# A change to a kernel

A Trainium2 kernel in Tile for eight cores. Each change is traced through the code before it is run; then its result is given, and at the end why.

## The inputs

From the reference program:

~~~python
kernel_name = 'mk_adaln_d1_jaxref_r8_d9799a'
~~~

The reference program's inputs, by name, type and shape, before any split over the cores:

~~~text
L0_attn_x: bfloat16 [8, 512, 128]
L0_attn_Wq: bfloat16 [128, 1024]
L0_attn_Wk: bfloat16 [128, 1024]
L0_attn_Wv: bfloat16 [128, 1024]
L0_attn_Wo: bfloat16 [1024, 128]
L0_attn_rel_emb: bfloat16 [32, 16]
L0_ffn_gate_w: bfloat16 [2, 128]
L0_ffn_w1: bfloat16 [2, 128, 512]
L0_ffn_b1: bfloat16 [2, 512]
L0_ffn_w2: bfloat16 [2, 512, 128]
L0_ffn_b2: bfloat16 [2, 128]
L0_ffn_sw1: bfloat16 [128, 512]
L0_ffn_sb1: bfloat16 [512]
L0_ffn_sw2: bfloat16 [512, 128]
L0_ffn_sb2: bfloat16 [128]
L0_c: bfloat16 [8, 128]
L0_wmod: bfloat16 [128, 768]
~~~

## The kernel

This version passes the check below.

~~~python
import numpy as np
import ml_dtypes
from concourse import mybir
import concourse.bass as bass
from concourse.kernels.custom_comms.mesh import tile_mesh_allgather_device
BF = mybir.dt.bfloat16
HF = mybir.dt.float16
F32 = mybir.dt.float32
AF = mybir.ActivationFunctionType
ALU = mybir.AluOpType
AX = mybir.AxisListType
BUCKET_STARTS = [0, 1, 2, 3, 4, 5, 6, 7, 8, 12, 16, 23, 32, 46, 64, 91]
ALPHA = 3.5
POOL_STEPS = (0, 1, 3, 5, 9, 11, 13)
SHARED_STEPS = (10, 12, 14)
def input_shard_spec():
    b = ("core_a", "core_b", "hbm")
    return {"L0_attn_x": (b, None, None), "L0_c": (b, None)}
def _bucket(d):
    n = -d
    base = 16 if n < 0 else 0
    n = abs(n)
    return base + sum(1 for s in BUCKET_STARTS[1:] if n >= s)
def kernel(tc, ins, outs):
    nc = tc.nc
    x_d, c_d = ins["L0_attn_x"], ins["L0_c"]
    out_d = outs[0]
    groups = [list(range(8))]
    E = mybir.EngineType
    oh = np.zeros((32, 512 + 128), np.float32)
    for i in range(511):
        oh[_bucket(255 - i), i] += 1.0
        oh[15, i] -= 1.0
    oh[31, 512:] += 1.0
    oh[15, 512:] -= 1.0
    oh_d = nc.inline_tensor(oh.astype(ml_dtypes.bfloat16), name="oh_tab")
    eye = np.eye(128, dtype=np.float32)
    rev = np.kron(np.eye(2), np.eye(64)[::-1])
    idh_d = nc.inline_tensor(np.concatenate([eye, rev], 1).astype(np.float16), name="idh_tab")
    idb_d = nc.inline_tensor(eye.astype(ml_dtypes.bfloat16), name="idb_tab")
    with tc.sbuf_pool(name="const", bufs=1) as cp, tc.sbuf_pool(name="work", bufs=2) as wp, \
            tc.psum_pool(name="ps", bufs=1) as ps, tc.manual_schedule(engines={E.PE, E.Activation, E.DVE, E.Pool, E.SP}):
        def mm(out, lhsT, rhs, start, stop, **kw):
            return nc.tensor.matmul(out, lhsT, rhs, start=start, stop=stop, **kw)
        def misc(shape, dtype=F32):
            return ps.tile(shape, dtype, name="m", tag="m", bufs=4)
        def big(shape=(128, 1024), dtype=F32):
            return ps.tile(list(shape), dtype, name="S", tag="S", bufs=2)
        x = cp.tile([128, 2, 2, 128], BF, name="x")
        ccol = cp.tile([128, 1], BF, name="ccol")
        idhr = cp.tile([128, 256], HF, name="idhr")
        idh = idhr[:, 0:128]
        wmod = cp.tile([128, 6, 128], BF, name="wmod")
        wk = cp.tile([128, 1024], BF, name="wk")
        wq = cp.tile([128, 1024], BF, name="wq")
        wv = cp.tile([128, 1024], BF, name="wv")
        idb = cp.tile([128, 128], BF, name="idb")
        rel = cp.tile([32, 16], BF, name="rel")
        oht = cp.tile([32, 640], BF, name="oht")
        rows = cp.tile([14, 128], BF, name="rows")
        nc.sync.dma_start(out=x[:], in_=x_d[0].rearrange("(h p b) d -> p h b d", p=128, b=2))
        nc.sync.dma_start(out=ccol[:], in_=c_d.rearrange("o d -> d o"))
        nc.gpsimd.dma_start(out=rel[:], in_=ins["L0_attn_rel_emb"][:, :])
        nc.gpsimd.dma_start(out=oht[:], in_=oh_d[:, :])
        wmod_d = ins["L0_wmod"].rearrange("k (s d) -> k s d", s=6)
        nc.sync.dma_start(out=wmod[:, 0:2, :], in_=wmod_d[:, 0:2, :])
        nc.sync.dma_start(out=idhr[:], in_=idh_d[:, :])
        nc.sync.dma_start(out=wk[:], in_=ins["L0_attn_Wk"][:, :])
        nc.sync.dma_start(out=wq[:], in_=ins["L0_attn_Wq"][:, :])
        nc.sync.dma_start(out=wv[:], in_=ins["L0_attn_Wv"][:, :])
        nc.sync.dma_start(out=wmod[:, 2:6, :], in_=wmod_d[:, 2:6, :])
        nc.sync.dma_start(out=idb[:], in_=idb_d[:, :])
        b1z = cp.tile([128, 1536], BF, name="b1z")
        wsrc = cp.tile([128, 512], BF, name="wsrc")
        nc.vector.memset(wsrc[:], 0.0)
        epsc = cp.tile([128, 1], F32, name="epsc")
        nc.vector.memset(epsc[:], 1e-5)
        tiny = cp.tile([128, 1], F32, name="tiny")
        nc.vector.memset(tiny[:], 1e-30)
        nc.scalar.preload_act_table_set("natural_log_exp_and_others")
        ones = cp.tile([128, 128], BF, name="ones")
        nc.gpsimd.memset(ones[:], 1.0)
        v = cp.tile([128, 4, 16, 65], HF, name="v")
        nc.gpsimd.memset(v[:, :, :, 64:65], 1.0)
        nc.gpsimd.memset(b1z[:], 0.0)
        nc.gpsimd.dma_start(out=b1z[0:1, 0:1024], in_=ins["L0_ffn_b1"].rearrange("(o e) h -> o (e h)", o=1))
        nc.gpsimd.dma_start(out=b1z[0:1, 1024:1536], in_=ins["L0_ffn_sb1"].rearrange("(o h) -> o h", o=1))
        nc.gpsimd.dma_start(out=rows[0:8, :], in_=ins["L0_ffn_b1"].rearrange("e (c p) -> (e c) p", p=128))
        nc.gpsimd.dma_start(out=rows[8:12, :], in_=ins["L0_ffn_sb1"].rearrange("(c p) -> c p", p=128))
        nc.gpsimd.dma_start(out=rows[12:14, :], in_=ins["L0_ffn_gate_w"][:, :])
        ones2 = cp.tile([128, 256], BF, name="ones2")
        nc.gpsimd.memset(ones2[:], 1.0)
        wps_ = [big()]
        def warm(n, w=512):
            for _ in range(n):
                mm(wps_[0][:, 0:w], wsrc[:, 0:128], wsrc[:, 0:w], True, True)
        def ln_stats(blocks, tag):
            n = len(blocks)
            st = wp.tile([128, n, 6], F32, name="st" + tag)
            mv = wp.tile([128, n, 2], F32, name="mv" + tag)
            for i, b in enumerate(blocks):
                nc.vector.bn_stats(st[:, i, :], b)
            for i, b in enumerate(blocks):
                nc.vector.bn_aggr(mv[:, i, :], st[:, i, :])
            return mv
        def ln_rstd(mv, n, tag):
            lv = wp.tile([128, n, 1], F32, name="lv" + tag)
            nc.scalar.activation(lv[:], mv[:, :, 1:2], AF.Ln, bias=epsc[:])
            rs = wp.tile([128, n, 1], F32, name="rs" + tag)
            nc.scalar.activation(rs[:], lv[:], AF.Exp, scale=-0.5)
            return rs
        en = cp.tile([128, 1], F32, name="en")
        sg = cp.tile([128, 1], F32, name="sg")
        shl = cp.tile([128, 2], BF, name="shl")
        xn = cp.tile([128, 4, 128], HF, name="xn")
        modc = cp.tile([128, 2], F32, name="modc")
        modd = cp.tile([128, 2], F32, name="modd")
        ca1, sa, cb1, sb = (t[:, j:j + 1] for t in (modc, modd) for j in range(2))
        hT = cp.tile([128, 512], HF, name="hT")
        def xnorm(eng, h, b, mv, rs):
            eng.tensor_scalar(xn[:, 2 * h + b, :], x[:, h, b, :], mv[:, b, 0:1], rs[:, b, :], ALU.subtract, ALU.mult)
        hTr = cp.tile([128, 512], HF, name="hTr")
        hp_ = {}
        def hperm(h, rev):
            t = hp_[h, rev] = misc([128, 2, 128])
            for b in range(2):
                mm(t[:, b ^ rev, :], xn[:, 2 * h + b, :], idhr[:, rev * 128:rev * 128 + 128], True, True)
        def hmod(h, rev):
            dst = (hTr if rev else hT)[:, h * 256:(h + 1) * 256].rearrange("k (p b) -> k b p", b=2)
            if rev:
                nc.scalar.activation(dst, hp_[h, rev][:], AF.Identity, bias=sa, scale=ca1)
            else:
                nc.vector.tensor_scalar(dst, hp_[h, rev][:], ca1, sa, ALU.mult, ALU.add)
        sq = cp.tile([128, 2, 8, 8], F32, name="sq")
        sqr = cp.tile([128, 16], BF, name="sqr")
        def squares(i):
            w = (wk, wq)[i]
            nc.scalar.activation(sq[:, i], w[:].rearrange("k (p s f) -> k p s f", p=8, f=16)[:, :, :, 0], AF.Square)
        def modulation(t_p, sc, sh):
            for j, sl in enumerate((sc, sh)):
                for i in range(2):
                    mm(t_p[:, j:j + 1], wmod[:, sl, :], shl[:, i:i + 1], i == 0, i == 1)
        def modulation_copy(t, t_p):
            nc.vector.tensor_scalar(t[:, 0:1], t_p[:, 0:1], 1.0, None, ALU.add)
            nc.vector.tensor_copy(t[:, 1:2], t_p[:, 1:2])
        K = {}
        warm(6)
        modc_p = misc([128, 2])
        L_p = misc([16, 512])
        ss_p = misc([128, 32])
        nc.scalar.activation(en[:], ccol[:], AF.Exp, scale=-1.0)
        mv0 = ln_stats([x[:, 0, b, :] for b in range(2)], "1")
        nc.vector.tensor_scalar(en[:], en[:], 1.0, None, ALU.add)
        nc.vector.reciprocal(sg[:], en[:])
        nc.vector.tensor_tensor(shl[:, 0:1], sg[:], ccol[:], ALU.mult)
        nc.vector.scalar_tensor_tensor(shl[:, 1:2], ccol[:], sg[:], shl[:, 0:1], ALU.mult, ALU.subtract)
        rs0 = ln_rstd(mv0, 2, "1")
        mm(L_p[:, 0:511], rel[:], oht[:, 0:511], True, True)
        mm(ss_p[:, 16:32], oht[:, 512:640], rel[:], True, True)
        EL = cp.tile([16, 512], BF, name="EL")
        nc.scalar.activation(EL[:, 0:511], L_p[:, 0:511], AF.Exp)
        mv1 = ln_stats([x[:, 1, b, :] for b in range(2)], "1")
        rs1 = ln_rstd(mv1, 2, "1")
        squares(0)
        modulation(modc_p, 1, 0)
        warm(2)
        xnorm(nc.vector, 0, 0, mv0, rs0)
        xnorm(nc.vector, 0, 1, mv0, rs0)
        hperm(0, 1)
        hperm(0, 0)
        modulation_copy(modc, modc_p)
        xnorm(nc.vector, 1, 0, mv1, rs1)
        xnorm(nc.vector, 1, 1, mv1, rs1)
        warm(1)
        hmod(0, 1)
        hperm(1, 1)
        hperm(1, 0)
        hmod(0, 0)
        squares(1)
        hmod(1, 1)
        with nc.allow_low_precision(reason="a scale estimate only"):
            nc.vector.tensor_reduce(sqr[:].rearrange("k (a p) -> k a p", a=2), sq[:], AX.X, ALU.add)
        hmod(1, 0)
        L_dram = nc.dram_tensor("L_dram", [16, 512], BF)
        E_dram = nc.dram_tensor("E_dram", [16, 512], BF)
        TE = [cp.tile([128, 2, 346], BF, name=f"TE{p}") for p in range(8)]
        def load_T(p, src):
            nc.sync.dma_start(out=TE[p][:], in_=bass.AP(src, 2 * p * 512, [[1, 128], [512, 2], [1, 346]]))
        wo = cp.tile([128, 8, 128], BF, name="wo")
        w1 = cp.tile([128, 3, 512], BF, name="w1")
        w2 = cp.tile([128, 12, 128], BF, name="w2")
        b2 = cp.tile([1, 3, 128], BF, name="b2")
        QT = [[None, None] for _ in range(8)]
        KT = [None] * 8
        def proj_k(p, halves=None, pool=misc):
            if KT[p] is None:
                KT[p] = cp.tile([128, 512], HF, name=f"KT{p}")
            for c in (halves or [slice(0, 512)]):
                t = pool([128, 512])
                mm(t[:, c], wk[:, p * 128:(p + 1) * 128], hTr[:, c], True, True)
                nc.vector.tensor_copy(KT[p][:, c], t[:, c])
        def proj_q(p, hf, copy=None, pool=misc):
            t = pool([128, 256])
            mm(t[:], wq[:, p * 128:(p + 1) * 128], hT[:, hf * 256:hf * 256 + 256], True, True)
            QT[p][hf] = cp.tile([128, 256], HF, name=f"QT{p}_{hf}")
            (copy or nc.vector.tensor_copy)(QT[p][hf][:], t[:])
        def proj_v(b, i, copy=None):
            t = misc([128, 512])
            mm(t[:], hTr[:, b * 128:(b + 1) * 128], wv[:, i * 512:(i + 1) * 512], True, True)
            (copy or nc.vector.tensor_copy)(v[:, b, i * 8:(i + 1) * 8, 0:64], t[:].rearrange("k (h d) -> k h d", d=64))
        ed = cp.tile([128, 16, 1], F32, name="ed")
        vp = cp.tile([128, 2, 16, 65], HF, name="vp")
        R = cp.tile([128, 2, 8, 4], F32, name="R")
        nshift = cp.tile([128, 8], F32, name="nshift")
        BAND = [{}, {}]
        for hf in range(2):
            for kb in range(4):
                lo = max(hf * 256, (kb - 1) * 128)
                hi = min(hf * 256 + 256, kb * 128 + 218)
                if hi > lo:
                    BAND[hf][kb] = (lo - hf * 256, lo - kb * 128 + 128, hi - lo)
        ctxn = [cp.tile([128, 2, 1024], HF, name=f"ctxn{h}") for h in range(2)]
        NS = 16
        St, Pt = {}, {}
        def scores(s, j):
            hf, p = divmod(s, 8)
            S = St[s, j] = big()
            for i in range(2):
                kb = 2 * j + i
                for h in range(2):
                    r = slice(64 * h, 64 * h + 64)
                    mm(S[:, h * 512 + i * 256:h * 512 + i * 256 + 256], KT[p][r, kb * 128:(kb + 1) * 128], QT[p][hf][r, :],
                       i == 0, False, tile_position=(64 * h, 0), skip_group_check=True)
        def expo(s, j):
            P = Pt[s, j] = wp.tile([128, 2, 2, 256], BF, name="P", tag="P", bufs=12)
            nc.scalar.activation(P[:].rearrange("k a b q -> k (a b q)"), St.pop((s, j))[:], AF.Exp, bias=nshift[:, s % 8:s % 8 + 1])
        def mult(s, j):
            hf, p = divmod(s, 8)
            for i in range(2):
                if 2 * j + i in BAND[hf]:
                    q0, t0, w = BAND[hf][2 * j + i]
                    eng = nc.gpsimd if s in POOL_STEPS or (s in SHARED_STEPS and 2 * j + i == 3) else nc.vector
                    band = Pt[s, j][:, :, i, q0:q0 + w]
                    eng.tensor_tensor(band, band, TE[p][:, :, t0:t0 + w], ALU.mult)
        def ctx(s):
            hf, p = divmod(s, 8)
            C = misc([128, 4, 65])
            Ps = [Pt.pop((s, 0)), Pt.pop((s, 1))]
            for qb in range(2):
                for h in range(2):
                    for kb in range(4):
                        vt = vp[:, kb - 2] if (kb > 2 * hf + qb + 1) else v[:, kb]
                        mm(C[:, qb * 2 + h, :], Ps[kb // 2][:, h, kb % 2, qb * 128:(qb + 1) * 128], vt[:, 2 * p + h, :],
                           kb == 0, kb == 3)
            nc.vector.reciprocal(R[:, hf, p, :], C[:, :, 64])
            nc.vector.tensor_tensor(
                ctxn[hf][:, :, p * 128:(p + 1) * 128].rearrange("k q (h d) -> k q h d", h=2),
                C[:, :, 0:64].rearrange("k (q h) d -> k q h d", q=2),
                R[:, hf, p, :].rearrange("k (q h o) -> k q h o", q=2, o=1).to_broadcast([128, 2, 2, 64]), ALU.mult)
        def late_a():
            m_p = misc([128, 4])
            modulation(m_p[:, 0:2], 4, 3)
            modulation(m_p[:, 2:4], 2, 5)
            modulation_copy(modd, m_p[:, 0:2])
            lo, g = cp.tile([128, 2], F32, name="lo"), cp.tile([128, 2], F32, name="g")
            nc.vector.tensor_scalar(lo[:], m_p[:, 2:4], -0.25, None, ALU.min)
            nc.vector.scalar_tensor_tensor(g[:], m_p[:, 2:4], 0.25, lo[:], ALU.max, ALU.subtract)
            nc.vector.scalar_tensor_tensor(g[:], m_p[:, 2:4], 0.0, g[:], ALU.is_ge, ALU.mult)
            gh = cp.tile([128, 2, 2], BF, name="gh")
            nc.vector.tensor_tensor(g[:], g[:], lo[:], ALU.add)
            nc.vector.tensor_copy(gh[:, 0, :], g[:])
            nc.vector.tensor_tensor(gh[:, 1, :], g[:], gh[:, 0, :], ALU.subtract)
            gr = K["gr"] = cp.tile([128, 4, 128], BF, name="gr")
            nc.gpsimd.tensor_copy(gr[:], gh[:].rearrange("k t s -> k (t s)").unsqueeze(2).to_broadcast([128, 4, 128]))
            rT_p = misc([128, 14], BF)
            nc.tensor.transpose(rT_p[:], rows[:], idb[0:14, 0:14])
            rT = K["rT"] = cp.tile([128, 14], F32, name="rT")
            nc.vector.tensor_copy(rT[:], rT_p[:])
            ng = cp.tile([128, 1], F32, name="ng")
            g0r = K["g0r"] = cp.tile([128, 2, 128], BF, name="g0r")
            nc.gpsimd.tensor_copy(g0r[:, 0, :], rT[:, 12:13].to_broadcast([128, 128]))
            nc.gpsimd.tensor_scalar(ng[:], rT[:, 13:14], -1.0, None, ALU.mult)
            nc.gpsimd.tensor_copy(g0r[:, 1, :], ng[:].to_broadcast([128, 128]))
        def late_b():
            g_p = misc([128, 2, 128])
            for s in range(2):
                for t in range(2):
                    mm(g_p[:, s, :], K["gr"][:, 2 * t + s, :], idb[:], t == 0, t == 1)
            ga = K["ga"] = cp.tile([128, 256], F32, name="ga")
            nc.vector.tensor_copy(ga[:], g_p[:].rearrange("k a d -> k (a d)"))
        def late_c():
            ga = K["ga"]
            wos = K["wos"] = cp.tile([128, 8, 128], BF, name="wos")
            nc.gpsimd.tensor_tensor(wos[:], wo[:], ga[:, 0:128].unsqueeze(1).to_broadcast([128, 8, 128]), ALU.mult)
        def late_d():
            ga = K["ga"]
            w2s = K["w2s"] = cp.tile([128, 12, 128], BF, name="w2s")
            nc.gpsimd.tensor_tensor(w2s[:], w2[:], ga[:, 128:256].unsqueeze(1).to_broadcast([128, 12, 128]), ALU.mult)
        def late_e():
            bt = misc([128, 128])
            for e in range(3):
                mm(bt[:], ones[0:1, :], b2[:, e, :], e == 0, e == 2)
            b2r = K["b2r"] = cp.tile([128, 128], F32, name="b2r")
            nc.vector.tensor_tensor(b2r[:], bt[:], K["ga"][:, 128:256], ALU.mult)
        ctxT = [cp.tile([128, 8, 256], HF, name=f"ctxT{h}") for h in range(2)]
        W = [{}, {}]
        def tr(hf, p0, n, copy=None, pool=misc):
            tp = pool([128, n, 256], HF)
            for i in range(n):
                for qb in range(2):
                    nc.tensor.transpose(tp[:, i, qb * 128:(qb + 1) * 128],
                                        ctxn[hf][:, qb, (p0 + i) * 128:(p0 + i + 1) * 128], idh[:])
            (copy or nc.vector.tensor_copy)(ctxT[hf][:, p0:p0 + n, :], tp[:])
        def attn_out(hf, pairs=range(8)):
            w = W[hf]
            if 0 in pairs:
                w["o_p"] = misc([128, 2, 128])
            for p in pairs:
                for b in range(2):
                    mm(w["o_p"][:, b, :], ctxT[hf][:, p, b::2], K["wos"][:, p, :], p == 0 and b == 0, False, skip_group_check=True)
        def x1_stats(hf):
            w = W[hf]
            for b in range(2):
                mm(w["o_p"][:, b, :], idb[:], x[:, hf, b, :], False, True, skip_group_check=True)
            st = wp.tile([128, 2, 6], F32, name="st2", tag="st2")
            w["mv"] = wp.tile([128, 2, 2], F32, name="mv2", tag="mv2")
            for b in range(2):
                nc.vector.bn_stats(st[:, b, :], w["o_p"][:, b, :])
            for b in range(2):
                nc.vector.bn_aggr(w["mv"][:, b, :], st[:, b, :])
        def x1_keep(hf):
            w = W[hf]
            x1b = w["x1b"] = wp.tile([128, 2, 128], F32, name="x1b", tag="x1b")
            nc.vector.tensor_tensor(x1b[:], w["o_p"][:], K["b2r"][:].unsqueeze(1).to_broadcast([128, 2, 128]), ALU.add)
        def ln2_rstd(hf):
            W[hf]["rs"] = ln_rstd(W[hf]["mv"], 2, "2")
        def ln2_norm(hf):
            w = W[hf]
            w["n2"] = wp.tile([128, 2, 128], HF, name="n2", tag="n2")
            for b in range(2):
                nc.vector.tensor_scalar(w["n2"][:, b, :], w["o_p"][:, b, :], w["mv"][:, b, 0:1], w["rs"][:, b, :], ALU.subtract, ALU.mult)
        def ln2_mod(hf):
            w = W[hf]
            h2_p = misc([128, 256], HF)
            for b in range(2):
                nc.tensor.transpose(h2_p[:, b * 128:(b + 1) * 128], w["n2"][:, b, :], idh[:])
            h2 = w["h2"] = wp.tile([128, 256], HF, name="h2", tag="h2")
            nc.vector.tensor_scalar(h2[:], h2_p[:], cb1, sb, ALU.mult, ALU.add)
            w["hid"] = wp.tile([128, 12, 256], BF, name="hid", tag="hid")
        def gate(hf):
            w = W[hf]
            h2 = w["h2"]
            gd = misc([128, 256])
            for t in range(2):
                mm(gd[:], K["g0r"][:, t, :], h2[:], t == 0, t == 1)
            mk = w["mk"] = wp.tile([128, 2, 256], HF, name="mk", tag="mk")
            nc.vector.scalar_tensor_tensor(mk[:, 0, :], gd[:], 0.0, h2[:], ALU.is_ge, ALU.mult)
            (nc.gpsimd if hf else nc.vector).tensor_tensor(mk[:, 1, :], h2[:], mk[:, 0, :], ALU.subtract)
        def hidden(hf, k, hp, eng, later=None):
            w = W[hf]
            e, ch = divmod(k, 4)
            rhs = w["h2"][:] if e == 2 else w["mk"][:, e, :]
            mm(hp, w1[:, e, ch * 128:(ch + 1) * 128], rhs, True, True)
            rT = K["rT"]
            def relu():
                if eng is nc.scalar:
                    nc.scalar.activation(w["hid"][:, k, :], hp, AF.Relu, bias=rT[:, k:k + 1])
                else:
                    nc.vector.tensor_scalar(w["hid"][:, k, :], hp, rT[:, k:k + 1], 0.0, ALU.add, ALU.max)
            if later is None:
                relu()
            else:
                later.append(relu)
        def hidden_bias(t, i, k):
            mm(t[:, i, :], b1z[:, k * 128:(k + 1) * 128], ones2[:], i % 2 == 0, False, skip_group_check=True)
        def hidden_sum(hf, t, i, k):
            w = W[hf]
            e, ch = divmod(k, 4)
            rhs = w["h2"][:] if e == 2 else w["mk"][:, e, :]
            mm(t[:, i, :], w1[:, e, ch * 128:(ch + 1) * 128], rhs, False, True, skip_group_check=True)
        def hidden_relu(hf, t, i, k, eng):
            o = W[hf]["hid"][:, k:k + 2, :]
            if eng is nc.scalar:
                nc.scalar.activation(o, t[:, i:i + 2, :], AF.Relu)
            else:
                nc.vector.tensor_scalar(o, t[:, i:i + 2, :], 0.0, None, ALU.max)
        ORDER = [8, 9, 10, 11, 0, 1, 2, 3, 4, 5, 6, 7]
        def down(hf, ks=range(12), pool=misc):
            w = W[hf]
            if 0 in ks:
                w["f_p"] = pool([128, 2, 128])
            for n in ks:
                for b in range(2):
                    mm(w["f_p"][:, b, :], w["hid"][:, ORDER[n], b * 128:(b + 1) * 128], K["w2s"][:, ORDER[n], :],
                       n == 0 and b == 0, n == 11, skip_group_check=True)
        def finish(hf):
            w = W[hf]
            w["fin"] = wp.tile([128, 258], BF, name="fin", tag="fin")
            nc.vector.tensor_tensor(w["fin"][:, 0:256].rearrange("k (b d) -> k b d", b=2), w["f_p"][:], w["x1b"][:], ALU.add)
            nc.gpsimd.tensor_copy(w["fin"][:, 256:258], K["badc"][:] if hf else ones[:, 0:2])
        def send(hf):
            n = 2 if hf else 1
            m = 128 // n
            pieces = [wp.tile([m, 8, 258], BF, name=f"every{n}{i}") for i in range(n)]
            with tc.collective(replica_groups=groups, shared_outs=[t[:] for t in pieces], sems=n) as cc:
                incs = [cc.remote_dma_broadcast_einops(t[:], W[hf]["fin"][i * m:(i + 1) * m, :], remote_sem=cc.sems[i], repeat="R p f -> S p R f")
                        for i, t in enumerate(pieces)]
                for i, t in enumerate(pieces):
                    cc.wait_inc(cc.sems[i], incs[i], acquire=[t[:]])
            for i, t in enumerate(pieces):
                t0 = hf * 256 + i * 2 * m
                nc.sync.dma_start(out=out_d[:, t0:t0 + 2 * m, :].rearrange("r (p b) d -> p r (b d)", b=2), in_=t[:, :, 0:256])
            return pieces[0]
        def check_rows():
            mx = wp.tile([128, 2], F32, name="mx")
            nc.vector.tensor_reduce(mx[:, 0:1], R[:], AX.XYZ, ALU.max)
            nc.vector.tensor_reduce(mx[:, 1:2], R[:], AX.XYZ, ALU.min)
            bad = wp.tile([128, 2], BF, name="bad")
            nc.gpsimd.tensor_scalar(bad[:, 0:1], mx[:, 0:1], 1e30, None, ALU.is_gt)
            nc.gpsimd.tensor_scalar(bad[:, 1:2], mx[:, 1:2], 1e-30, None, ALU.is_lt)
            K["bad"] = bad
        def check_sum():
            bad_p = misc([128, 2])
            mm(bad_p[:], ones[:], K["bad"][:], True, True)
            badc = K["badc"] = cp.tile([128, 2], BF, name="badc")
            nc.vector.tensor_copy(badc[:], bad_p[:])
        def exact_attention():
            l_p = misc([16, 512])
            mm(l_p[:, 0:511], rel[:], oht[:, 0:511], True, True)
            L = wp.tile([16, 512], BF, name="L")
            nc.vector.tensor_copy(L[:, 0:511], l_p[:, 0:511])
            nc.sync.dma_start(out=L_dram[:, 0:511], in_=L[:, 0:511])
            for p in range(8):
                load_T(p, L_dram)
            d_p = misc([128, 16])
            mm(d_p[:], oht[:, 512:640], rel[:], True, True)
            dl = wp.tile([128, 16], F32, name="dl")
            nc.vector.tensor_copy(dl[:], d_p[:])
            for h in range(16):
                p, r = h // 2, slice(64 * (h % 2), 64 * (h % 2) + 64)
                for q in range(4):
                    hf, qb = divmod(q, 2)
                    S = misc([128, 512])
                    band = [kb for kb in range(4) if abs(kb - q) <= 1]
                    mm(S[:], QT[p][hf][r, qb * 128:(qb + 1) * 128], KT[p][r, :], True, False, tile_position=(64 * (h % 2), 0), skip_group_check=True)
                    for kb in band:
                        t0 = (q - kb) * 128 + 128
                        w = min(128, 346 - t0)
                        mm(S[0:w, kb * 128:(kb + 1) * 128], TE[p][:, h % 2, t0:t0 + w], idb[:], False, kb == band[-1], skip_group_check=True)
                    sb = wp.tile([128, 512], F32, name="xs", tag="xs")
                    far = min(512, (q + 2) * 128)
                    nc.vector.tensor_copy(sb[:, 0:far], S[:, 0:far])
                    if far < 512:
                        nc.vector.tensor_scalar(sb[:, far:512], S[:, far:512], dl[:, h:h + 1], None, ALU.add)
                    m = wp.tile([128, 3], F32, name="xm", tag="xm")
                    nc.vector.tensor_reduce(m[:, 0:1], sb[:], AX.X, ALU.max)
                    nc.vector.tensor_scalar(m[:, 1:2], m[:, 0:1], -1.0, None, ALU.mult)
                    Pq = wp.tile([128, 512], HF, name="xp", tag="xp")
                    nc.scalar.activation(Pq[:], sb[:], AF.Exp, bias=m[:, 1:2])
                    Pt_p = misc([128, 4, 128], HF)
                    for kb in range(4):
                        nc.tensor.transpose(Pt_p[:, kb, :], Pq[:, kb * 128:(kb + 1) * 128], idh[:])
                    Pk = wp.tile([128, 4, 128], HF, name="xk", tag="xk")
                    nc.vector.tensor_copy(Pk[:], Pt_p[:])
                    C = misc([128, 65])
                    for kb in range(4):
                        mm(C[:], Pk[:, kb, :], v[:, kb, h, :], kb == 0, kb == 3)
                    nc.vector.reciprocal(m[:, 2:3], C[:, 64:65])
                    nc.vector.tensor_scalar(ctxn[hf][:, qb, h * 64:(h + 1) * 64], C[:, 0:64], m[:, 2:3], None, ALU.mult)
        def fallback(every):
            cnt = wp.tile([1, 1], F32, name="cnt")
            nc.vector.tensor_reduce(cnt[:], every[0:1, :, 256:258], AX.XYZ, ALU.add)
            cnti = wp.tile([1, 1], mybir.dt.int32, name="cnti")
            nc.vector.tensor_copy(cnti[:], cnt[:])
            rv = nc.values_load(cnti[:], min_val=0, max_val=4096)
            with tc.If(rv > 0):
                exact_attention()
                for hf in range(2):
                    tr(hf, 0, 4)
                    tr(hf, 4, 4)
                    attn_out(hf)
                    x1_stats(hf)
                    x1_keep(hf)
                    ln2_rstd(hf)
                    ln2_norm(hf)
                    ln2_mod(hf)
                    gate(hf)
                    for k in range(12):
                        hp = misc([128, 256])
                        hidden(hf, k, hp[:], nc.vector)
                    down(hf)
                    finish(hf)
                    send(hf)
        proj_k(0, [slice(0, 256)])
        proj_q(0, 0, nc.scalar.copy)
        mm(ss_p[:, 0:16], ones[:], sqr[:], True, True)
        prod = cp.tile([128, 8], F32, name="prod")
        nc.vector.tensor_copy(prod[:], ss_p[:, 0:8])
        nc.vector.tensor_tensor(prod[:], prod[:], ss_p[:, 8:16], ALU.mult)
        proj_k(0, [slice(256, 512)])
        nc.scalar.activation(prod[:], prod[:], AF.Ln, bias=tiny[:])
        nc.scalar.activation(prod[:], prod[:], AF.Exp, scale=0.5)
        nc.scalar.mul(nshift[:], prod[:], -ALPHA)
        scores(0, 0)
        scores(0, 1)
        expo(0, 0)
        nc.scalar.activation(ed[:, :, 0], ss_p[:, 16:32], AF.Exp)
        proj_q(1, 0)
        proj_k(1)
        proj_v(0, 0)
        nc.sync.dma_start(out=E_dram[:, 0:511], in_=EL[:, 0:511])
        load_T(0, E_dram)
        load_T(1, E_dram)
        for p in range(2, 8):
            load_T(p, E_dram)
        nc.sync.dma_start(out=wo[:], in_=ins["L0_attn_Wo"].rearrange("(c p) d -> p c d", p=128))
        nc.sync.dma_start(out=w1[:, 0:2, :], in_=ins["L0_ffn_w1"].rearrange("e d h -> d e h"))
        nc.sync.dma_start(out=w1[:, 2, :], in_=ins["L0_ffn_sw1"][:, :])
        nc.sync.dma_start(out=w2[:, 0:8, :], in_=ins["L0_ffn_w2"].rearrange("e (c p) d -> p (e c) d", p=128))
        nc.sync.dma_start(out=w2[:, 8:12, :], in_=ins["L0_ffn_sw2"].rearrange("(c p) d -> p c d", p=128))
        nc.sync.dma_start(out=b2[:, 0:2, :], in_=ins["L0_ffn_b2"].rearrange("(o e) d -> o e d", o=1))
        nc.sync.dma_start(out=b2[:, 2, :], in_=ins["L0_ffn_sb2"].rearrange("(o d) -> o d", o=1))
        def vprime(i):
            for kb in range(2):
                o = vp[:, kb, 8 * i:8 * i + 8]
                nc.gpsimd.tensor_tensor(o, v[:, 2 + kb, 8 * i:8 * i + 8], ed[:, 8 * i:8 * i + 8].to_broadcast([128, 8, 65]), ALU.mult)
        hA = list(ORDER)
        later = []
        def hid(eng=nc.vector):
            hp = misc([128, 256])
            hidden(0, hA.pop(0), hp[:], eng, later if eng is nc.scalar else None)
        K_, Q_, V_ = (lambda p: lambda: proj_k(p)), (lambda p, h: lambda: proj_q(p, h)), (lambda b, i: lambda: proj_v(b, i))
        QA = lambda p: lambda: proj_q(p, 0, nc.scalar.copy)
        fill = {
            0: ([V_(1, 0)], [QA(2), K_(2)]),
            1: ([V_(2, 0), V_(3, 0), lambda: vprime(0)], [Q_(3, 0), K_(3)]),
            2: ([late_a, V_(0, 1)], [QA(4), K_(4)]),
            3: ([V_(1, 1), V_(2, 1)], [Q_(5, 0), K_(5)]),
            4: ([V_(3, 1), QA(6), late_b], [K_(6)]),
            5: ([Q_(7, 0), K_(7)], [late_c]),
            6: ([Q_(0, 1), Q_(1, 1)], [late_d]),
            7: ([Q_(2, 1)], [late_e, lambda: tr(0, 0, 4)]),
            8: ([Q_(3, 1)], [lambda: attn_out(0, range(4))]),
            9: ([Q_(4, 1), lambda: tr(0, 4, 4)], [lambda: attn_out(0, range(4, 8)), lambda: x1_stats(0), lambda: x1_keep(0)]),
            10: ([Q_(5, 1)], [lambda: ln2_rstd(0)]),
            11: ([lambda: ln2_norm(0), Q_(6, 1)], [lambda: ln2_mod(0)]),
            12: ([Q_(7, 1), lambda: gate(0), hid], [hid, lambda: hid(nc.scalar)]),
            13: ([hid, lambda: hid(nc.scalar)], [hid, lambda: hid(nc.scalar)]),
            14: ([lambda: tr(1, 0, 4), hid], [hid, lambda: hid(nc.scalar)]),
            15: ([hid], [hid, lambda: tr(1, 4, 2), lambda: attn_out(1, range(4))]),
        }
        ctx_at = {(3, 1): 0, (4, 0): 2, (4, 1): 1, (5, 1): 3, (6, 0): 4, (7, 1): 5}
        ctx_at.update({(8, 0): 6, (8, 1): 7, (9, 1): 8, (11, 0): 9, (11, 1): 10, (13, 0): 11, (13, 1): 12, (15, 0): 13, (15, 1): 14})
        unit = lambda u: (u // 2, u % 2 ^ (u // 2 == NS - 1))
        for u in range(2 * NS):
            s, j = divmod(u, 2)
            if u and u + 1 < 2 * NS:
                scores(*unit(u + 1))
            if u:
                expo(*unit(u))
            while later:
                later.pop(0)()
            if s in POOL_STEPS and s != 1:
                mult(s, j)
            if (s, j) == (2, 0):
                mult(1, 0)
                mult(1, 1)
            if (s, j) == (4, 1):
                vprime(1)
            if u and (u - 1) // 2 not in POOL_STEPS:
                mult(*unit(u - 1))
            if s < 6:
                for f in fill[s][j]:
                    f()
            if (s, j) in ctx_at:
                ctx(ctx_at[s, j])
            if s >= 6:
                for f in fill[s][j]:
                    f()
        while later:
            later.pop(0)()
        mult(*unit(2 * NS - 1))
        ctx(NS - 1)
        attn_out(1, [4, 5])
        down(0, range(4))
        tr(1, 6, 2)
        down(0, range(4, 8))
        attn_out(1, [6, 7])
        x1_stats(1)
        down(0, range(8, 12))
        ln2_rstd(1)
        x1_keep(1)
        finish(0)
        send(0)
        tiles = [big((128, 4, 256)), big((128, 4, 256)), misc([128, 2, 256]), misc([128, 2, 256])]
        where = [(tiles[0], 0), (tiles[0], 2), (tiles[1], 0), (tiles[1], 2), (tiles[2], 0), (tiles[3], 0)]
        for g in range(6):
            for i in range(2):
                hidden_bias(where[g][0], where[g][1] + i, ORDER[2 * g + i])
        ln2_norm(1)
        check_rows()
        ln2_mod(1)
        gate(1)
        for gs in ((0, 1), (2, 3), (4,), (5,)):
            for g in gs:
                for i in range(2):
                    hidden_sum(1, where[g][0], where[g][1] + i, ORDER[2 * g + i])
            for g in gs:
                hidden_relu(1, *where[g], ORDER[2 * g], nc.scalar if g in (0, 1, 4) else nc.vector)
            if gs[0] == 2:
                down(1, range(2))
            if gs[0] == 4:
                check_sum()
                down(1, range(2, 4))
        down(1, range(4, 8))
        down(1, range(8, 12))
        finish(1)
        fallback(send(1))
~~~

## The check

Each version is built for the chip and then run in the instruction-level simulator with its race detector on. The run must end, and the outputs must be finite and agree with the reference within bounds. A version can fail by a data race, a semaphore race, a deadlock, NaN or inf, wrong values, a read of memory that it has not written, or a refusal by the build. The simulator fills memory that was never written with NaN and refuses most reads of bytes that still belong to an earlier tile. Tile gives a tile its slot at its first write; tiles of one tag take their slots in the order in which the code first writes them, while other ready work may be reordered; a deadlock over slots is found when the kernel is built. The race detector takes semaphore waits and drains, with what follows from them, as order. Queue order serves between TensorE's matmuls and transposes, except in the row-tile case below; on another engine it does not order a compute instruction's write after an earlier compute instruction's read, whatever the distance. It also counts as data races, when nothing orders them, two engines on one PSUM bank and 32-partition quadrant, reads included; two matmuls from different row tiles of one tiling mode into one bank and quadrant; and two Pool instructions in which different Q7 cores both read or both write the same 16 partitions, the cores being counted from each operand's start partition. A wait on an engine's compute instruction covers its earlier compute instructions. Most reads of SBUF or PSUM bytes last written under another tensor's name are refused, padding included.

## Change 1, to the kernel above

~~~diff
--- before.py
+++ after.py
@@ -12,7 +12,7 @@
 BUCKET_STARTS = [0, 1, 2, 3, 4, 5, 6, 7, 8, 12, 16, 23, 32, 46, 64, 91]
 ALPHA = 3.5
 POOL_STEPS = (0, 1, 3, 5, 9, 11, 13)
-SHARED_STEPS = (10, 12, 14)
+SHARED_STEPS = (10, 12)
 def input_shard_spec():
     b = ("core_a", "core_b", "hbm")
     return {"L0_attn_x": (b, None, None), "L0_c": (b, None)}
@@ -531,26 +531,43 @@
             hidden(0, hA.pop(0), hp[:], eng, later if eng is nc.scalar else None)
         K_, Q_, V_ = (lambda p: lambda: proj_k(p)), (lambda p, h: lambda: proj_q(p, h)), (lambda b, i: lambda: proj_v(b, i))
         QA = lambda p: lambda: proj_q(p, 0, nc.scalar.copy)
-        fill = {
-            0: ([V_(1, 0)], [QA(2), K_(2)]),
-            1: ([V_(2, 0), V_(3, 0), lambda: vprime(0)], [Q_(3, 0), K_(3)]),
-            2: ([late_a, V_(0, 1)], [QA(4), K_(4)]),
-            3: ([V_(1, 1), V_(2, 1)], [Q_(5, 0), K_(5)]),
-            4: ([V_(3, 1), QA(6), late_b], [K_(6)]),
-            5: ([Q_(7, 0), K_(7)], [late_c]),
-            6: ([Q_(0, 1), Q_(1, 1)], [late_d]),
-            7: ([Q_(2, 1)], [late_e, lambda: tr(0, 0, 4)]),
-            8: ([Q_(3, 1)], [lambda: attn_out(0, range(4))]),
-            9: ([Q_(4, 1), lambda: tr(0, 4, 4)], [lambda: attn_out(0, range(4, 8)), lambda: x1_stats(0), lambda: x1_keep(0)]),
-            10: ([Q_(5, 1)], [lambda: ln2_rstd(0)]),
-            11: ([lambda: ln2_norm(0), Q_(6, 1)], [lambda: ln2_mod(0)]),
-            12: ([Q_(7, 1), lambda: gate(0), hid], [hid, lambda: hid(nc.scalar)]),
-            13: ([hid, lambda: hid(nc.scalar)], [hid, lambda: hid(nc.scalar)]),
-            14: ([lambda: tr(1, 0, 4), hid], [hid, lambda: hid(nc.scalar)]),
-            15: ([hid], [hid, lambda: tr(1, 4, 2), lambda: attn_out(1, range(4))]),
+        C_ = lambda s: lambda: ctx(s)
+        call = lambda f, *a: lambda: f(*a)
+        hidS = call(hid, nc.scalar)
+        work = {
+            0: [V_(1, 0)],
+            1: [QA(2), K_(2)],
+            2: [V_(2, 0), V_(3, 0), call(vprime, 0)],
+            3: [Q_(3, 0), K_(3)],
+            4: [late_a, V_(0, 1)],
+            5: [QA(4), K_(4)],
+            6: [V_(1, 1), V_(2, 1)],
+            7: [Q_(5, 0), K_(5), C_(0)],
+            8: [V_(3, 1), QA(6), late_b, C_(2)],
+            9: [K_(6), C_(1)],
+            10: [Q_(7, 0), K_(7)],
+            11: [late_c, C_(3)],
+            12: [Q_(0, 1), C_(4)],
+            13: [late_d, late_e],
+            14: [Q_(1, 1)],
+            15: [C_(5)],
+            16: [Q_(2, 1), C_(6)],
+            17: [call(tr, 0, 0, 4)],
+            18: [Q_(3, 1), C_(7)],
+            19: [call(attn_out, 0, range(4))],
+            20: [Q_(4, 1), call(tr, 0, 4, 4)],
+            21: [C_(8)],
+            22: [Q_(5, 1), call(attn_out, 0, range(4, 8)), call(x1_stats, 0), call(x1_keep, 0)],
+            23: [C_(9), call(ln2_rstd, 0)],
+            24: [call(ln2_norm, 0), Q_(6, 1), C_(10)],
+            25: [call(ln2_mod, 0)],
+            26: [Q_(7, 1), call(gate, 0), hid],
+            27: [hidS, C_(11)],
+            28: [hid, C_(12), hidS],
+            29: [call(tr, 1, 0, 4), hidS],
+            30: [C_(13), hid],
+            31: [C_(14), hid, hidS],
         }
-        ctx_at = {(3, 1): 0, (4, 0): 2, (4, 1): 1, (5, 1): 3, (6, 0): 4, (7, 1): 5}
-        ctx_at.update({(8, 0): 6, (8, 1): 7, (9, 1): 8, (11, 0): 9, (11, 1): 10, (13, 0): 11, (13, 1): 12, (15, 0): 13, (15, 1): 14})
         unit = lambda u: (u // 2, u % 2 ^ (u // 2 == NS - 1))
         for u in range(2 * NS):
             s, j = divmod(u, 2)
@@ -569,19 +586,22 @@
                 vprime(1)
             if u and (u - 1) // 2 not in POOL_STEPS:
                 mult(*unit(u - 1))
-            if s < 6:
-                for f in fill[s][j]:
-                    f()
-            if (s, j) in ctx_at:
-                ctx(ctx_at[s, j])
-            if s >= 6:
-                for f in fill[s][j]:
-                    f()
+            for f in work[u]:
+                f()
         while later:
             later.pop(0)()
         mult(*unit(2 * NS - 1))
+        tr(1, 4, 2)
+        attn_out(1, range(4))
+        hidS()
         ctx(NS - 1)
+        while later:
+            later.pop(0)()
+        hidS()
+        hidS()
         attn_out(1, [4, 5])
+        while later:
+            later.pop(0)()
         down(0, range(4))
         tr(1, 6, 2)
         down(0, range(4, 8))
~~~

### Trace

1. The diff, hunk by hunk.
 - `SHARED_STEPS` loses 14. The kb 3 band multiply of step 14 moves from Pool to Vector, on a `P` tile and `TE[6]`.
 - `fill` and `ctx_at` become one table `work[u]` for u 0..31, with `C_`, `call` and `hidS`. It touches PSUM tag `m` (4 slots), SBUF tag `P` (12 slots), `ctxn`, `ctxT`, `QT`, `KT`, `v` and `hid`.
 - The loop body runs `for f in work[u]`.
 - The tail gains `tr(1, 4, 2)`, `attn_out(1, range(4))`, three `hidS()` calls and two flushes of `later`.

2. `SHARED_STEPS`. With s = 14, `eng` is `nc.vector` for every kb. The operands are bf16 SBUF tiles starting at partition 0, legal for Vector. The multiply of units 28 and 29 is issued at u = 29 and u = 30, because 14 is not in `POOL_STEPS`. `ctx(14)` is in `work[31]`, after both. This closes.

3. Are the projections still traced before `scores`? At u the loop calls `scores(*unit(u + 1))` before `work[u]`.
 - u = 3 takes step 2, whose `QA(2), K_(2)` ran at u = 1.
 - u = 9 takes step 5, from u = 7.
 - u = 11 takes step 6: `QA(6)` at 8 and `K_(6)` at 9.
 - u = 13 takes step 7, from u = 10.
 - u = 15 takes step 8: `Q_(0, 1)` at 12.
 - u = 17 takes step 9: `Q_(1, 1)` at 14.
 - u = 29 takes step 15: `Q_(7, 1)` at 26.
 Every one is earlier, and no `None` in `QT` or `KT` is met.

4. Do the ctx calls find their multiplies and values? `ctx(0)` at u = 7 needs v heads 0 and 1 of all four blocks, written by u = 2, and `vprime(0)` at 2. `ctx(2)` at 8 needs the multiplies of units 4 and 5, issued at 5 and 6. `ctx(4)` at 12 needs heads 8 and 9. Their v comes from `V_(0, 1)` at 4, `V_(1, 1), V_(2, 1)` at 6 and `V_(3, 1)` at 8, and `vprime(1)` still runs at (4, 1), which is u = 9. `ctx(13)` at 30 needs the Pool multiplies at 26 and 27. `ctx(15)` follows `mult(*unit(2 * NS - 1))` in the tail. All closed.

5. Can `P` exhaust its 12 slots? At u = 7 eight tiles have been written and none released before `ctx(0)`. At u = 15 there are 16 written and 10 released (ctx 0, 2, 1, 3, 4), so 6 live. At u = 30 there are 31 written and ctx 0..12 have released 26, so 5 live. There is no slot cycle on `P`.

6. The transposes. `tr(0, 0, 4)` at 17 needs ctx 0..3, done by 11. `tr(0, 4, 4)` at 20 needs ctx 4..7, the last at 18. `tr(1, 0, 4)` at 29 needs ctx 8..11, the last at 27. `tr(1, 4, 2)` in the tail needs ctx 12 and 13, at 28 and 30. `tr(1, 6, 2)` follows `ctx(NS - 1)`. `attn_out(0, range(4))` at 19 reads `wos` from `late_c` at 11, and `x1_keep` at 22 reads `b2r` from `late_e` at 13, whose `ga` is from 8. Each source is traced first.

7. Tag `m`, four slots. From u = 19 the `o_p` of half 0 holds one slot until `ln2_norm(0)` at 24, and the other tiles between are short-lived: Q copies, the `tr` tile, C tiles. In the tail `o_p` of half 1 is held, then `hidS` takes one whose Relu is deferred in `later`, then C of `ctx(15)`. That makes three held. The flush then appends the Relu, two `hidS` take two slots, and `down(0, range(4))` takes `f_p` after a second flush. Relu is issued before any fifth tile is needed, so no slot cycle appears.

8. Order of `later`. Does an unflushed Relu precede its reader? `work[31]` leaves one, flushed right after the loop. The tail's first is flushed after `ctx(NS - 1)`, and the last two before `down(0, range(4))`. `down` is therefore never traced ahead of a pending Relu.

9. The count of hidden blocks. `hA = list(ORDER)` has 12 entries, and each `hid` or `hidS` pops one. The old table: step 12 gives 3, step 13 gives 4, step 14 gives 3, step 15 gives 2, a total of 12. The new table:
 - u = 26: 1, popping 8.
 - u = 27: 1, popping 9.
 - u = 28: 2, popping 10 and 11.
 - u = 29: 1, popping 0.
 - u = 30: 1, popping 1.
 - u = 31: 2, popping 2 and 3.
 - Tail: 1 after `attn_out(1, range(4))`, popping 4, then 2, popping 5 and 6.
 The total is 11. `hA` ends as [7].

10. Is block 7 of half 0 written by anything else? `w["hid"] = wp.tile([128, 12, 256], ...)` is made in `ln2_mod(0)`. Its only writers are `hidden`'s `relu` and `hidden_relu`. `hidden_relu` is called with half 1 only, whose tile is the second slot of tag `hid`. The `hidden(hf, k, ...)` loop in `fallback` runs later, inside the `If`, on a new tile. Nothing writes `[:, 7, :]` of this tile.

11. Is it read? `down(0, range(8, 12))` reaches n = 11 and reads `w["hid"][:, ORDER[n], b * 128:(b + 1) * 128]`, with `ORDER[11]` = 7, for b = 0 and 1, as the stationary operand. The tile is the first ever written under tag `hid`, so its slot held no earlier tile and block 7 is memory never written. The simulator holds NaN there. If the read itself were let through, `f_p` would be NaN and `finish(0)` would send it; the unwritten read comes first.

12. Weighing. Scheduling, slots and operand legality closed in steps 2 to 8. The short count in step 9 is certain on every schedule and on all eight cores: a matmul reads 256 bf16 elements per partition that no instruction has written. The forecast is a refusal for a read of unwritten memory, with NaN as the lesser alternative naming of the same fault.

Verdict before the run: it reads memory that it has not written, or goes out of bounds (chance of passing: 2 in 100).

### Result

The version read memory that it had not written, or went out of bounds.

~~~text
concourse.bass_interp.WorkerFailure: Worker process crashed during simulation: 1 (exit code 1), 2 (exit code 1), 3 (exit code 1), 4 (exit code 1), 5 (exit code 1), 6 (exit code 1), 7 (exit code 1), 8 (exit code 1)
Worker 1 raised RuntimeError: Attempt to read data for sbuf tensor hid_935 (id: 131) accessed memory that's uninitialized
(The other workers' errors are in this exception's `raised`, and on stderr.)
~~~

## Trying a fix

Steps 9 to 11 found this fault: `hid_935`, refused on worker 1, is the `hid` tile whose block 7 stays unwritten because eleven pops serve twelve blocks. A repair owes the twelfth pop before `down(0, range(8, 12))`; the tail, where blocks 5 and 6 are popped, keeps the table intact.

~~~diff
--- before.py
+++ after.py
@@ -600,4 +600,5 @@
         hidS()
         hidS()
+        hid()
         attn_out(1, [4, 5])
         while later:
~~~

The added `hid()` pops 7 and emits its Vector Relu at once, so all twelve blocks are written before `down` reads the last four. The new risk is tag `m`: `o_p`, two pending tiles and this one fill four slots. The C tile's last reads are traced earlier, and the flush comes before `f_p`, so no slot cycle is expected. A race hidden behind the refusal remains possible but unlikely. Chance of passing: 90 in 100.

The patched version passed the check.

The run confirms that the twelfth pop clears the refusal, and that the outputs agree and no slot cycle or race appears with the extra `m` tile; the patched version was not run on a chip. The patch cures the fault and gives up nothing of the change. Block 7's Relu runs on Vector. By the code (not run), a third `hidS()` ahead of the flush before `down(0, range(4))` would also supply the block, with its Relu on the Scalar engine.

## Why change 1 failed

The deciding rule, that memory never written is NaN and that a version can fail by a read of it, is the check's. Before the change, the pops of `fill` matched the length of `hA`, and that count alone protected the read; nothing asserts that the list is empty. A chip would be harmed too (not run): by the code, whatever bytes the slot held would enter `f_p`, then `fin`, in place of the activations of expert 1's last 128 hidden units.

The trace in hindsight. The forecast before the run was right, by the true cause, and steps 9 to 11 decided it. Three wordings are false: in step 7 the flush does not append the Relu, it pops and runs the one that `hidden` appended; in step 11 `finish(0)` would not send the NaN, it would write it into `fin`, which `send(0)` then sends; in step 12 the 256 elements are read by two matmuls, 128 for each b. The patched version adds only one `hid()` in the tail, so its pass also supports, for this checker, the closings of steps 2 to 6 and 8, and that of step 7 with one more `m` tile. No step rested on left-out lines.

To carry over. When a schedule table whose entries pop from a shared work list is rewritten and part of it moves to a tail, count the pops over table and tail against the list's length, and find which block the last reader would miss.
